# A change to a kernel

A Trainium2 kernel in raw Bass. Each change is traced through the code before it is run; then its result is given, and at the end why.

## The inputs

From the reference program:

~~~python
kernel_name = 'mk_gps_d2_gnn_r16_a26f34'
~~~

The reference program's inputs, by name, type and shape:

~~~text
x: float32 [3125, 256]
src: int32 [100000]
dst: int32 [100000]
edge_weight: float32 [100000]
L0_gnn_W_self: float32 [256, 256]
L0_gnn_W_neighbor: float32 [256, 256]
L0_gnn_bias: float32 [256]
L0_mix_W_qkv: float32 [256, 768]
L0_mix_b_qkv: float32 [768]
L0_mix_W_out: float32 [256, 256]
L0_mix_b_out: float32 [256]
L0_ffn_W1: float32 [256, 1024]
L0_ffn_b1: float32 [1024]
L0_ffn_Wg: float32 [1024, 8]
L0_ffn_bg: float32 [8]
L0_ffn_Wd: float32 [8, 1024, 256]
L0_ffn_bd: float32 [8, 256]
L1_gnn_weight: float32 [256, 256]
L1_gnn_bias: float32 [256]
L1_mix_Wq: float32 [256, 256]
L1_mix_bq: float32 [256]
L1_mix_Wk: float32 [256, 256]
L1_mix_bk: float32 [256]
L1_mix_Wv: float32 [256, 256]
L1_mix_bv: float32 [256]
L1_mix_Wo: float32 [256, 256]
L1_mix_bo: float32 [256]
L1_mix_W1: float32 [256, 1024]
L1_mix_b1: float32 [1024]
L1_mix_W2: float32 [1024, 256]
L1_mix_b2: float32 [256]
L1_mix_ln1_g: float32 [256]
L1_mix_ln1_b: float32 [256]
L1_mix_ln2_g: float32 [256]
L1_mix_ln2_b: float32 [256]
L1_ffn_Wg: float32 [256, 8]
L1_ffn_bg: float32 [8]
L1_ffn_W1: float32 [8, 256, 512]
L1_ffn_b1: float32 [8, 512]
L1_ffn_W2: float32 [8, 512, 256]
L1_ffn_b2: float32 [8, 256]
~~~

## The kernel

This version passes the check below. Parts that the changes do not touch are left out, as marked.

~~~python
import math
from contextlib import ExitStack
import concourse.bass as bass
from concourse import mybir
F32 = mybir.dt.float32
BF16 = mybir.dt.bfloat16
I32 = mybir.dt.int32
ALU = mybir.AluOpType
ACT = mybir.ActivationFunctionType
AX = mybir.AxisListType
N, E, D = 3125, 100000, 256
B = 125
NB = N // B
# ... lines 14 to 20 stand in the diff
H0, E0 = 1024, 8
# ... lines 22 to 28 left out
NS = NB // G
HALVES = ((0, 3 * B), (3 * B, G * B))
PT = 2 * B
MAXP = -(-N // PT)
CAP = N + PT
TAIL = G * B + PT
AB, P0 = 4, 9
AP = 4
ALL = tuple(range(GR))
LO, HI = ALL[:GR // 2], ALL[GR // 2:]
MID = {"rows": ((0, LO),), "heads": ((0, HI),), "norm": ((1, LO),), "hidden": ((1, HI),),
       "aggs": ((2, ALL),), "elu": ((3, LO),), "ranks": ((3, HI),)}
LAST = {"heads": ((0, ALL),), "norm": ((1, ALL),), "sums": ((2, ALL),)}
CSR = {3: (0,), 4: (1, 2), 5: (3, 4)}
NQ, NL = NS + 1, 3
ds = bass.ds
def take(eng, sem, n=1):
    eng.wait_ge(sem, n)
    eng.sem_clear(sem)
class Chain:
    def __init__(self, eng, sem):
        self.eng, self.sem, self.n = eng, sem, 0
# ... lines 51 to 54 left out
    def restart(self):
        if self.n:
            self.eng.sem_clear(self.sem)
        self.n = 0
def program(nc, a, out):
    ctx = ExitStack()
    with ctx:
        def sb(name, shape, dt=F32):
            return ctx.enter_context(nc.sbuf_tensor(name, shape, dt))
        def sem(name):
            return ctx.enter_context(nc.semaphore(name))
        def pair(name):
            return [sem(name + "0"), sem(name + "1")]
# ... lines 68 to 73 stand in the diff
        rows_a = nc.dram_tensor("rows_a", (N, 2 * D), F32).ap()
        rows_b = nc.dram_tensor("rows_b", (N, 3 * D), F32).ap()
        agg_rows0 = nc.dram_tensor("agg_rows0", (N, D), F32).ap()
        agg_rows1 = nc.dram_tensor("agg_rows1", (N, D + 1), F32).ap()
        rows_x = nc.dram_tensor("rows_x", (N, D), F32).ap()
        sorted_in = nc.dram_tensor("sorted_in", (E0 * CAP, D + 1), F32).ap()
        marks = nc.dram_tensor("marks", (4, D), F32).ap()
        expert_rows = nc.dram_tensor("expert_rows", (N, D), F32).ap()
        tile_min = nc.dram_tensor("tile_min", (TR, TC), F32).ap()
# ... lines 83 to 89 stand in the diff
        base = sb("base", [B, NB])
# ... lines 91 to 108 left out
        dst_tail = sb("dst_tail", [B, 1])
# ... lines 110 to 123 stand in the diff
        p_tab = sb("p_tab", [B, NB])
        ids_next, ids_held = sb("ids_next", [B, 2]), sb("ids_held", [B, 2])
        ids_cur = sb("ids_cur", [B, 2], I32)
# ... lines 127 to 139 left out
        adj = [w_adj[0:B, NB * 128 * i:NB * 128 * (i + 1)].rearrange("p (c d) -> p c d", c=NB) for i in range(2)]
# ... lines 141 to 143 left out
        w_h = sb("w_h", [128, KC, H0])
# ... lines 145 to 156 stand in the diff
        kvd = sb("kvd", [128, KC, 132])
# ... lines 158 to 168 left out
        def cut(at, n, parts=B):
            return arena[0:parts, at:at + n]
        row_a = cut(0, 2560).rearrange("p (i n) -> p i n", i=G)
        row_b = cut(2560, 3840).rearrange("p (i n) -> p i n", i=G)
        x1, f_out = (cut(n, 1280).rearrange("p (i n) -> p i n", i=G) for n in (6400, 8965))
# ... lines 174 to 185 left out
        n_big = cut(6400, 6400).rearrange("p (b d) -> p b d", b=NB)
        y_big = xg[0:B, 0:NB, 0:D]
# ... lines 188 to 196 stand in the diff
        b_tmp = agg_t[:, 0:D]
        agg_s = cut(10245, G * (D + 1)).rearrange("p (i n) -> p i n", i=G)
        kvf = cut(17800, 512, 128)
# ... lines 200 to 228 left out
        seen_in = [sem(f"edge_windows_loaded{g}") for g in range(NS)]
# ... lines 230 to 239 stand in the diff
        tail_full, tail_free, tail_oh_full = sem("tail_rows_full"), sem("tail_free"), sem("tail_onehot_full")
        pool_s = sem("pool_steps")
        agg_full, agg_free = sem("agg_ps_full"), sem("agg_ps_free")
        t_act, t_free = pair("turned_ps_full"), pair("turned_ps_free")
        h_act, h_dve, h_free = pair("hidden_ps_full"), pair("proj_ps_full"), pair("hidden_ps_free")
        y_dve, y_free = pair("y_ps_full"), pair("y_ps_free")
# ... lines 246 to 268 left out
        yout_full, ids_full, ids_free = pair("results_full"), sem("next_ids_full"), sem("next_ids_free")
# ... lines 270 to 292 left out
        def flat(ap):
            return ap.rearrange("p a d -> p (a d)")
# ... lines 295 to 421 left out
        def _(pool):
# ... lines 423 to 458 left out
            pool.sem_inc(xf_full, 1)
            tiles = a["dst"].rearrange("(t e) -> t e", e=B)
            for b in range(NB):
                pool.indirect_dma_start(near_i[:, b, :], None, tiles,
                                        bass.IndirectOffsetOnAxis(ap=first_i[:, b:b + 1], axis=0)).then_inc(near_in, 16)
            take(pool, first_rows)
            for g in range(NS):
                for i in range(G):
                    b = G * g + i
                    pool.indirect_dma_start(
                        seen[g][:, i, :, :].rearrange("p a k -> p (a k)").bitcast(I32), None, a["windows"],
                        bass.IndirectOffsetOnAxis(ap=first_i[:, b:b + 1], axis=0)).then_inc(seen_in[g], 16)
            for j in range(2):
# ... lines 472 to 486 stand in the diff
                with pool.Fori(0, n) as c:
                    at = nc.s_assert_within(pool.snap(lo + c), 0, NT - 1,
                                            skip_runtime_bounds_check_because="a block's last tile lies inside the list")
                    take(pool, tail_free)
                    pool.dma_start(edge_tail[:, :], a["edges"][ds(at * B, B), :]).then_inc(tail_in, 16)
                    pool.wait_ge(tail_in, pool.snap((before + begin + c + 1) * 16))
# ... lines 493 to 527 left out
            def scatter(n, src):
                take(pool, pos_full)
                for k in range(n):
                    for i in range(G):
                        pool.indirect_dma_start(
                            sorted_in, bass.IndirectOffsetOnAxis(ap=pos_cur[:, k, i:i + 1], axis=0),
                            src[:, i, :], None).then_inc(scattered, 16)
            def zero_tails(layer):
                take(pool, tails_known)
                for e in range(E0):
                    tail = pool.value_load(tail_tab[0:1, e:e + 1], min_val=CAP * e, max_val=CAP * e + N - G * B)
                    pool.dma_start(sorted_in[ds(tail, TAIL), :].rearrange("(i p) d -> p i d", p=B),
                                   pad_rows[:, :].unsqueeze(1).to_broadcast([B, TAIL // B, D + 1])).then_inc(tails_stored, 16)
# ... lines 541 to 547 stand in the diff
                gather(0, b, feat0, 0)
            pool.wait_ge(graph_done, 1)
# ... lines 550 to 554 left out
            pool.wait_ge(rowx_free, 16)
# ... lines 556 to 565 stand in the diff
                gather(1, b, feat1, total)
            pool.wait_ge(graph_done, 2)
# ... lines 568 to 573 left out
        def _(pe):
            def mm(o, w, r, first, last, check=True):
                return pe.matmul(o, w, r, start=first, stop=last, skip_group_check=not check)
            def zero(ps, cols, start, stop):
                return mm(ps[:, 0:cols], zero_w[:, :], zero_r[:, 0:cols], start, stop, False)
# ... lines 579 to 590 left out
                    pe.sem_clear(t_full)
# ... lines 592 to 598 stand in the diff
            for r in range(KC):
                for c in range(KC):
                    last = turn(ps_y[0], 128 * (KC * r + c), wqkvs[:, r, 2 * D + 128 * c:2 * D + 128 * c + 128], 128)
            last.then_inc(w_prep_ps, 1)
            take(pe, w_prep)
            for r in range(KC):
                for c in range(KC):
                    mm(ps_y[1][:, D * r:D * r + D], t4f[:, 128 * (KC * r + c):128 * (KC * r + c) + 128],
                       wo[:, c, :], c == 0, c == KC - 1)
            for c in range(KC):
# ... lines 609 to 651 stand in the diff
                    with pe.Fori(0, n) as c:
                        take(pe, tail_oh_full)
                        pe.wait_ge(tail_full, pe.snap((before + begin + c + 1) * 16))
                        if layer == 0:
                            mm(ps_agg[0:B, 260:260 + NB], row_tail[:, :], col_tail[:, :], False, False, False)
# ... lines 657 to 672 stand in the diff
                    for half, (lo, hi) in enumerate(HALVES):
                        take(pe, h_free[half])
# ... lines 675 to 677 left out
                        last.then_inc(h_act[half], 1)
# ... lines 679 to 684 left out
            def ranks():
# ... lines 686 to 690 left out
                mm(ps_t[0][0:B, E0 * G:E0 * G + E0], ones[0:B, 0:B], cum[:, G - 1, :], True, True).then_inc(ps_full, 1)
# ... lines 692 to 728 left out
            for s in range(NS):
                take(pe, v_full)
                turn_rows(y)
                for i in range(G):
# ... lines 733 to 740 left out
                    last.then_inc(y_dve[i % 2], 1)
# ... lines 742 to 755 left out
            zero(ps_kv, 512, False, True).then_inc(sums_full, 1)
# ... lines 757 to 759 left out
            mm(ps_t[0][:, 0:1], ones[0:B, :], covered[:, NB:NB + 1], True, True).then_inc(seen_ps, 1)
# ... lines 761 to 765 left out
            last.then_inc(y_dve[0], 1)
# ... lines 767 to 772 left out
            last.then_inc(y_dve[1], 1)
            pe.wait_ge(l_wh, 64)
# ... lines 775 to 781 stand in the diff
                    aggregate(q * 2 + j, j % 2, 0, 0)
            def layer0(s, more, final=False):
# ... lines 784 to 787 left out
                take(pe, v_full)
# ... lines 789 to 798 stand in the diff
                for i in range(G):
# ... lines 800 to 806 left out
            def project1(s):
                pe.wait_ge(nodes_full, s + 1)
                turn_rows(n_big[:, G * s:G * s + G, :])
                for i in range(G):
# ... lines 811 to 818 left out
                    last.then_inc(y_dve[i % 2], 1)
# ... lines 820 to 832 left out
            total = pe.value_load(cum_tab[0:1, NB:NB + 1], min_val=NB, max_val=MAXT * NB)
            for s in range(NS):
                project1(s)
# ... lines 836 to 843 stand in the diff
            aggregate(NQ - 1, (NQ - 1) % 2, 1, total)
# ... lines 845 to 847 left out
            def mixer(b, plan):
# ... lines 849 to 860 left out
                for i in range(G):
# ... lines 862 to 865 left out
                    last.then_inc(y_dve[i % 2], 1)
# ... lines 867 to 874 left out
                for i in range(G):
# ... lines 876 to 878 left out
                    last.then_inc(y_dve[i % 2], 1)
# ... lines 880 to 905 left out
        def _(act):
            chain = Chain(act, act_s)
            def copy_turned(n):
                for i in range(G):
# ... lines 910 to 912 left out
                    act.sem_inc(t_free[i % 2], 1)
# ... lines 914 to 921 left out
            def units(slot, n, b, func):
                for j in range(n):
                    for half, (lo, hi) in enumerate(HALVES):
                        take(act, h_act[half])
                        last = act.activation(ht[:, slot + j, lo:hi], ps_h[half][:, 0:hi - lo], func, bias=b(j))
                        if j < n - 1 or half == 0:
                            last.then_inc(h_free[half], 1)
                chain(last)
# ... lines 930 to 949 stand in the diff
                chain.restart()
            def keep_slots(groups):
                for g in groups:
                    for i in range(G):
                        n = G * g + i
# ... lines 955 to 961 stand in the diff
                    act.sem_inc(slot_used, 1)
# ... lines 963 to 966 left out
            def experts(layer, n, b):
                def copy_pair():
# ... lines 969 to 971 left out
                    act.sem_inc(t_free[0], 1)
# ... lines 973 to 1013 left out
                keep_slots(CSR.get(s, ()))
# ... lines 1015 to 1035 stand in the diff
                copy_turned(4)
                agg(1, LO)
# ... lines 1038 to 1061 left out
            with act.Fori(0, NS - 2) as s:
# ... lines 1063 to 1068 stand in the diff
                root(sd[:, :])
                messages(s)
            with act.Fori(0, NS) as s:
# ... lines 1072 to 1086 stand in the diff
                beside("rows", b, plan)
# ... lines 1088 to 1121 left out
        def _(dve):
# ... lines 1123 to 1127 left out
            def each(op, full, free):
                for i in range(G):
                    take(dve, full[i % 2])
                    last = op(i)
                    if i < G - 1:
                        last.then_inc(free[i % 2], 1)
                chain(last)
                dve.sem_inc(free[(G - 1) % 2], 1)
# ... lines 1136 to 1231 left out
            chain(dve.memset(st2[:, :], 0.0))
# ... lines 1233 to 1264 stand in the diff
                with dve.Fori(0, n):
# ... lines 1266 to 1271 left out
                    if layer == 0:
# ... lines 1273 to 1281 left out
                        ts(oh_tail[:, :], iota, dst_tail[:, 0:1], w_tail,
                           ALU.is_equal, ALU.mult).then_inc(tail_oh_full, 1)
                    else:
                        ts(oh_tail[:, :], iota, dst_tail[:, 0:1], None, ALU.is_equal).then_inc(tail_oh_full, 1)
# ... lines 1286 to 1304 left out
            def make_slots(groups):
                chain.restart()
                for g in groups:
# ... lines 1308 to 1324 left out
                    chain(tt(f3, f1, part(3), ALU.subtract))
# ... lines 1326 to 1335 stand in the diff
                take(dve, seen_ps)
                chain(ts(flag[:, 0:1], ps_t[0][:, 0:1], float(E), None, ALU.is_equal))
                dve.sem_inc(t_free[0], 1)
# ... lines 1339 to 1343 left out
                chain(dve.tensor_copy(tail_n[:, :], n_f[:, :]))
# ... lines 1345 to 1351 stand in the diff
            def running(masks):
# ... lines 1353 to 1362 left out
            def attend0(s, more):
                take(dve, xa_in, 32)
                dve.sem_inc(v_full, 1)
                for i in range(G):
                    take(dve, h_dve[i % 2])
                    tt(row_b[:, i, 0:512], ps_h[i % 2][0:B, :], bias0[:, 0:512], ALU.add).then_inc(h_free[i % 2], 1)
# ... lines 1369 to 1373 left out
                    if i < G - 1:
                        last.then_inc(y_free[i % 2], 1)
                chain(last)
                dve.sem_inc(y_free[0], 1)
# ... lines 1378 to 1403 left out
                dve.sem_inc(t_free[0], 1)
# ... lines 1405 to 1415 left out
            for c in range(KC):
                last = ts(kvf[:, D * c:D * c + D], ps_kv[:, D * c:D * c + D], st2[:, c:c + 1], 1.0 / math.sqrt(N),
# ... lines 1418 to 1424 stand in the diff
            dve.sem_inc(y_free[0], 1)
# ... lines 1426 to 1428 left out
            dve.sem_inc(y_free[1], 1)
            take(dve, rowa_free, 16)
# ... lines 1431 to 1444 stand in the diff
                chain(tt(lg[:, :, :], pr, cnt[:, :].unsqueeze(1).to_broadcast([B, G, E0]), ALU.add))
                chain(tt(cnt[:, :], cnt[:, :], ps_t[0][0:B, E0 * G:E0 * G + E0], ALU.add))
                dve.sem_inc(t_free[0], 1)
# ... lines 1448 to 1470 left out
            def experts(layer):
                for e in range(E0):
                    trips = dve.value_load(pair_tab[0:1, e:e + 1], min_val=1, max_val=MAXP)
                    first = dve.value_load(before_tab[0:1, e:e + 1], min_val=e, max_val=2 * N // PT + e)
                    dve.wait_ge(w_full[e % 2], loads(layer, e))
                    chain.restart()
                    with dve.Fori(0, trips) as t:
# ... lines 1478 to 1480 left out
                        for i in range(2):
                            dve.wait_ge(y_landed[layer][i], dve.snap((first + t + 1) * 16))
# ... lines 1483 to 1485 left out
                            dve.sem_inc(y_free[i], 1)
# ... lines 1487 to 1489 left out
                    if layer == 1 or e == E0 - 1:
                        for i in range(2):
                            dve.wait_ge(y_landed[layer][i], dve.snap((first + trips + 1) * 16))
# ... lines 1493 to 1495 left out
                dve.sem_inc(ids_free, 1)
# ... lines 1497 to 1516 stand in the diff
                landed = s * (16 * G) + 16
                dve.wait_ge(scattered, landed if isinstance(s, int) else dve.snap(landed))
# ... lines 1519 to 1527 stand in the diff
                chain(tt(lg[:, :, :], pg, bg_bc[:, :].unsqueeze(1).to_broadcast([B, G, 8]), ALU.add))
                dve.sem_inc(t_free[0], 1)
# ... lines 1530 to 1535 left out
                chain(tt(lt[:, :, :], lt[:, :, :], wide(st[:, 3, :]), ALU.mult))
# ... lines 1537 to 1550 stand in the diff
                h, n = h_big[:, at, :], n_big[:, at, :]
# ... lines 1552 to 1560 left out
            def project1(s):
                take(dve, k4_used)
                dve.memset(v1[:, :, :, 128:129], 1.0)
                for i in range(G):
                    take(dve, h_dve[i % 2])
                    tt(row_a[:, i, :], ps_h[i % 2][0:B, :], bias1[:, 0:512], ALU.add).then_inc(h_free[i % 2], 1)
# ... lines 1567 to 1569 left out
                    if i < G - 1:
                        last.then_inc(y_free[i % 2], 1)
                chain(last)
                dve.sem_inc(y_free[0], 1)
# ... lines 1574 to 1585 left out
                chain.restart()
# ... lines 1587 to 1592 stand in the diff
            root()
# ... lines 1594 to 1610 left out
            for h in range(4):
                p = slice(DH * h, DH * h + DH)
                kv = ps_kv[p, 0:258].rearrange("p (c n) -> p c n", c=KC)
# ... lines 1614 to 1635 stand in the diff
                beside("rows", s, plan)
                for i in range(G):
# ... lines 1638 to 1645 left out
                    if i < G - 1:
                        last.then_inc(h_free[i % 2], 1)
                chain(last)
                dve.sem_inc(h_free[0], 1)
# ... lines 1650 to 1664 left out
            def graph(s, plan):
# ... lines 1666 to 1673 left out
                chain(last)
# ... lines 1675 to 1681 stand in the diff
                dve.sem_inc(act_in, 1)
# ... lines 1683 to 1688 left out
                landed = s * (32 * G) + 16 * (NB + 1)
                dve.wait_ge(scattered, landed if isinstance(s, int) else dve.snap(landed))
# ... lines 1691 to 1697 left out
                dve.sem_inc(t_free[0], 1)
# ... lines 1699 to 1720 left out
def edge_rows(dst, src, weight):
    import numpy as np
    edges = np.stack([np.ascontiguousarray(v).view(np.int32) for v in (dst, src, weight)], axis=1)
    after = np.tile(np.array([[-1, 0, 0]], np.int32), (SL, 1))
    at = np.arange(0, E + 1, WS)[:, None] + np.arange(SL)[None, :]
# ... lines 1726 to 1744 left out
~~~

## The check

Each version is built for the chip and then run in the instruction-level simulator with its race detector on. The run must end, and the outputs must be finite and agree with the reference within bounds. A version can fail by a data race, a semaphore race, a deadlock, NaN or inf, wrong values, a read of memory that it has not written, or a refusal by the build. The simulator fills memory that was never written with NaN and refuses most reads of bytes that still belong to an earlier tile. The race detector takes semaphore waits and drains, with what follows from them, as order. Queue order serves between TensorE's matmuls and transposes, except in the row-tile case below; on another engine it does not order a compute instruction's write after an earlier compute instruction's read, whatever the distance. It also counts as data races, when nothing orders them, two engines on one PSUM bank and 32-partition quadrant, reads included; two matmuls from different row tiles of one tiling mode into one bank and quadrant; and two Pool instructions in which different Q7 cores both read or both write the same 16 partitions, the cores being counted from each operand's start partition. A wait on an engine's compute instruction covers its earlier compute instructions. Most reads of SBUF or PSUM bytes last written under another tensor's name are refused, padding included.

## Change 1, to the kernel above

~~~diff
--- before.py
+++ after.py
@@ -14,7 +14,8 @@
 KC = D // 128
 NT = E // B
 TR, TC = 100, NT // 100
-GR, GJ = 4, 8
+GR, GJ = 4, 16
+QJ = 4
 SL, WS = 64, 4
 HW = 2 * NB
 MAXT = NT
@@ -68,6 +69,7 @@
         banks = [ctx.enter_context(nc.psum_tensor(f"bank{i}", [128, 512], F32)) for i in range(8)]
         ps_agg, ps_kv = banks[0], banks[7]
         ps_t, ps_h, ps_y = banks[1:3], banks[3:5], banks[5:7]
+        ps_adj = (banks[7], banks[6])
         ps_u = (banks[3], banks[4], banks[2], banks[7])
         feat0 = nc.dram_tensor("feat0", (N, D), F32).ap()
         feat1 = nc.dram_tensor("feat1", (N, D), F32).ap()
@@ -83,7 +85,8 @@
         tile_max = nc.dram_tensor("tile_max", (TR, TC), F32).ap()
         block_lo = nc.dram_tensor("block_lo", (NB, 1), I32).ap()
         block_n = nc.dram_tensor("block_n", (NB, 1), I32).ap()
-        slots = nc.dram_tensor("slots", (NB * 128, 5 * SL), BF16).ap()
+        slots = nc.dram_tensor("slots", (NB * 128, 3 * SL), F32).ap()
+        counts = nc.dram_tensor("counts", (N, NB * 128), BF16).ap()
         ident = sb("ident", [128, 128])
         iota_all = sb("iota_all", [128, B])
         iota = iota_all[0:B, :]
@@ -110,14 +113,12 @@
         src_tail = sb("src_tail", [B, 4])
         xg = sb("xg", [B, NB + 1, D + 1])
         oh_tail, row_tail, col_tail = sb("oh_tail", [B, B]), sb("row_tail", [B, B]), sb("col_tail", [B, NB])
-        row_hot = sb("row_hot", [128, GR, B * 2 * GJ], BF16)
-        col_hot = sb("col_hot", [128, GR, HW * 2 * GJ], BF16)
-        row_hots = [row_hot[:, k, :].rearrange("p (r j) -> p r j", j=2 * GJ) for k in range(GR)]
-        col_hots = [col_hot[:, k, :].rearrange("p (c j) -> p c j", j=2 * GJ) for k in range(GR)]
+        row_hot = sb("row_hot", [128, 2, GJ, B])
+        count_a = sb("count_a", [128, NB * 64])
         ident_b = sb("ident_b", [128, 128], BF16)
         col_no = sb("col_no", [128, HW])
         covered, flag, first_f, first_i = (
-            sb("covered", [B, NB + 1]), sb("flag", [128, 3]), sb("first_f", [B, 3, NB]), sb("first_i", [B, NB], I32))
+            sb("covered", [B, NB + 1]), sb("flag", [128, 2]), sb("first_f", [B, 3, NB]), sb("first_i", [B, NB], I32))
         id_half = sb("id_half", [B, NB])
         inv_out = sb("inv_out", [B, NB])
         pos_cur = sb("pos_cur", [B, 2, G], I32)
@@ -145,12 +146,9 @@
         w_x = sb("w_x", [128, 8 * D])
         wqkvs = w_x[:, :].rearrange("p (c n) -> p c n", c=KC)
         w2m = w_x[:, :].rearrange("p (j n) -> p j n", j=JF)
-        wqkv1 = sb("wqkv1", [128, KC, 3 * D])
-        hot_tab = wqkv1[:, :, :].rearrange("p c n -> p (c n)")
-        row_no = hot_tab[:, 0:500].bitcast(BF16).rearrange("p (r j) -> p r j", j=GJ)
-        col_nos = hot_tab[:, 500:900].bitcast(BF16).rearrange("p (c j) -> p c j", j=2 * GJ)
-        slot_cur = [hot_tab[:, 900 + 160 * i:1060 + 160 * i].bitcast(BF16).rearrange("p (a j) -> p a j", j=SL)
-                    for i in range(2)]
+        w_qc = sb("w_qc", [128, NB * 64])
+        wqkv1 = w_qc[:, 0:KC * 3 * D].rearrange("p (c n) -> p c n", c=KC)
+        count_cur = [t[0:B, :].bitcast(BF16).rearrange("p (c d) -> p c d", c=NB) for t in (count_a, w_qc)]
         wn = sb("wn", [128, KC, D])
         wo = sb("wo", [128, KC, D])
         kvo = sb("kvo", [128, KC, D])
@@ -188,9 +186,9 @@
         slot_src = cut(15360, G * 5 * 3 * SL // 2).bitcast(BF16).rearrange("p (i a k) -> p i a k", i=G, a=5)
         t_near = cut(15360 - NT, NT)
         slot_f = [cut(10245 + G * SL * i, G * SL).rearrange("p (i k) -> p i k", i=G) for i in range(4)]
-        slot_out = [cut(11530 + 160 * i, 160, 128).bitcast(BF16) for i in range(2)]
-        wcol = [cut(2560 + 1200 * k, 1200, 128) if k < 3 else cut(8965, 1200, 128) for k in range(GR)]
-        wcol_hots = [w.bitcast(BF16).rearrange("p (n c j) -> p n c j", n=3, j=2 * GJ) for w in wcol]
+        slot_out = [cut(11530 + 192 * i, 192, 128) for i in range(2)]
+        slot_cur = [cut(8965 + 192 * i, 192, 128).rearrange("p (a j) -> p a j", j=SL) for i in range(2)]
+        col_hot = [cut(2560 + 1600 * k, 1600, 128).rearrange("p (j n) -> p j n", j=GJ) for k in range(2)]
         deg_all = cut(17800, NB * HW).rearrange("p (b n) -> p b n", b=NB)
         q1 = cut(2560, 1280).rearrange("p (i n) -> p i n", i=G)
         agg_t = sb("agg_t", [B, D + 1])
@@ -230,10 +228,13 @@
         slot_made, slot_used, slot_stored = sem("slots_made"), sem("slots_turned"), pair("slots_stored")
         all_seen, seen_ps = sem("edges_counted"), sem("edges_counted_ps")
         slot_in, slot_free = pair("slots_loaded"), pair("slots_used")
-        adj_ps_full, adj_ps_free = sem("adjacency_ps_full"), sem("adjacency_ps_free")
-        hot_full = [sem(f"hot_full{k}") for k in range(GR)]
-        hot_free = [sem(f"hot_free{k}") for k in range(GR)]
-        xf_full, graph_done, numbers_made = sem("features0_loaded"), sem("graph_summed"), sem("hot_numbers_made")
+        adj_ps_full, adj_ps_free = pair("adjacency_ps_full"), pair("adjacency_ps_free")
+        hot_full, hot_free = pair("hot_full"), pair("hot_free")
+        count_full, count_used, count_stored = pair("counts_full"), pair("counts_used"), pair("counts_stored")
+        counts_copied = sem("counts_copied")
+        counts_kept, count_in = sem("all_counts_stored"), pair("counts_loaded")
+        adj_in, adj_used = pair("adjacency_in"), pair("adjacency_used")
+        xf_full, graph_done, tables_free = sem("features0_loaded"), sem("graph_summed"), sem("projections_done")
         l_w1 = sem("w_qkv1_loaded")
         w_prep, w_prep_ps = sem("weights_prepared"), sem("weights_prepared_ps")
         tail_in, tail_known = sem("tail_edges_loaded"), sem("tail_edges_known")
@@ -472,15 +473,27 @@
                 pool.wait_ge(slot_stored[j], 16 * ((NB + 1 - j) // 2))
             pool.wait_ge(tables_loaded, 64)
             pool.wait_ge(feat0_stored, 80)
-            def slots_in(layer, b):
-                g = layer * NB + b
-                if g >= 2:
+            def slots_in(b):
+                if b >= 2:
                     take(pool, slot_free[b % 2])
                 pool.dma_start(slot_cur[b % 2].rearrange("p a j -> p (a j)"),
                                slots[b * 128:b * 128 + 128, :]).then_inc(slot_in[b % 2], 16)
+            def counts_in(b):
+                pool.dma_start(flat(count_cur[b % 2]), counts[b * B:b * B + B, :]).then_inc(count_in[b % 2], 16)
+            def adjacency_in(b):
+                pool.wait_ge(count_in[b % 2], 16 * (b // 2 + 1))
+                if b >= 2:
+                    take(pool, adj_used[b % 2])
+                pool.tensor_copy(adj[b % 2], count_cur[b % 2]).then_inc(counts_copied, 1)
+                take(pool, counts_copied)
+                pool.sem_inc(adj_in[b % 2], 1)
+                if b + 2 < NB:
+                    counts_in(b + 2)
             def gather(layer, b, feat, before):
-                if b + 2 < NB:
-                    slots_in(layer, b + 2)
+                if layer == 0 and b + 2 < NB:
+                    slots_in(b + 2)
+                if layer == 1 and b + 1 < NB:
+                    adjacency_in(b + 1)
                 lo = pool.value_load(lo_tab[0:1, b:b + 1], min_val=0, max_val=NT - 1)
                 n = pool.value_load(tail_n[0:1, b:b + 1], min_val=1, max_val=MAXT)
                 begin = pool.value_load(cum_tab[0:1, b:b + 1], min_val=0, max_val=MAXT * NB)
@@ -541,7 +554,7 @@
                 pool.wait_ge(tails_stored, 16 * E0 * (layer + 1))
             pool.wait_ge(tabs_ready, 1)
             for b in range(2):
-                slots_in(0, b)
+                slots_in(b)
             for b in range(NB):
                 if b >= P0 + AB and (b - P0) % AB == 0:
                     scatter(1, y_ids)
@@ -556,10 +569,12 @@
             pool.dma_start(h_big, by_part(rows_x)).then_inc(rowx_in, 16)
             expert_results(0)
             pool.wait_ge(msg_stored, 16 * NS)
-            take(pool, numbers_made)
             total = pool.value_load(cum_tab[0:1, NB:NB + 1], min_val=NB, max_val=MAXT * NB)
-            for b in range(2):
-                slots_in(1, b)
+            pool.wait_ge(counts_kept, 1)
+            counts_in(0)
+            take(pool, tables_free)
+            counts_in(1)
+            adjacency_in(0)
             for b in range(NB):
                 if b > NQ + AP and (b - NQ - 1) % AP == 0:
                     scatter(2, r_ids)
@@ -592,7 +607,7 @@
             def at(k, i):
                 return t4[:, k, B * i:B * i + B]
             pe.wait_ge(const_full, 1)
-            for s in hot_free + [tail_free, agg_free] + t_free + h_free + y_free:
+            for s in hot_free + [adj_ps_free[1], tail_free, agg_free] + t_free + h_free + y_free:
                 pe.sem_inc(s, 1)
             pe.wait_ge(l_w0, 112)
             take(pe, w_prep)
@@ -609,43 +624,46 @@
                 last = mm(ps_t[0][0:B, 0:D], bv_rows[:, c, :], wo[:, c, :], c == 0, c == KC - 1)
             last.then_inc(w_prep_ps, 1)
             take(pe, w_prep)
-            def adjacency(layer, k, half):
-                if half == 0:
-                    take(pe, hot_full[k])
-                take(pe, adj_ps_free)
-                for i in range(GJ):
-                    j = GJ * half + i
-                    if layer == 0:
-                        mm(ps_agg[0:B, 260:260 + HW], row_hots[k][:, :, j], col_hots[k][:, :, j], False, False, False)
-                    for n in range((3, 1)[layer]):
-                        col = col_hots[k] if layer else wcol_hots[k][:, n, :, :]
-                        last = mm(ps_kv[0:B, HW * i:HW * i + HW], row_hots[k][:, :, j], col[:, :, j],
-                                  n == 0, n == (2, 0)[layer])
-                last.then_inc(adj_ps_full, 1)
-                if half == 1:
-                    zero(ps_agg, 16, False, False).then_inc(hot_free[k], 1)
+            def adjacency(k, q):
+                x, y = row_hot[:, k % 2, :, :], col_hot[k % 2]
+                if q == 0:
+                    take(pe, hot_full[k % 2])
+                take(pe, adj_ps_free[q % 2])
+                for i in range(QJ):
+                    last = mm(ps_adj[q % 2][0:B, 2 * HW * i:2 * HW * i + 2 * HW], x[:, QJ * q + i, :], y[:, QJ * q + i, :],
+                              True, True)
+                last.then_inc(adj_ps_full[q % 2], 1)
+                if q == GJ // QJ - 1:
+                    zero(ps_agg, 16, False, False).then_inc(hot_free[k % 2], 1)
             def open_sums():
                 take(pe, agg_free)
-                zero(ps_agg, 260 + HW, True, False)
-            def first_adjacency(layer):
+                zero(ps_agg, 260 + NB, True, False)
+            def first_adjacency():
+                take(pe, y_free[1])
                 open_sums()
                 for k in ALL:
-                    for half in range(2):
-                        adjacency(layer, k, half)
+                    for q in range(GJ // QJ):
+                        adjacency(k, q)
             def aggregate(b, par, layer, before, groups=ALL, first=False, last=False):
                 cols = D + layer
                 if groups[0] == 0:
                     if not first:
                         open_sums()
-                    if last:
-                        take(pe, adj_ps_free)
+                    if layer == 1:
+                        take(pe, adj_in[par])
+                    elif last:
+                        for n in range(2):
+                            take(pe, adj_ps_free[n])
+                        pe.sem_inc(y_free[1], 1)
                 for k in groups:
-                    for half in range(2):
-                        g = 2 * k + half
-                        if not last:
-                            adjacency(layer, k, half)
-                        for c in range(3 * g, NB if g == 2 * GR - 1 else 3 * g + 3):
+                    for q in range(GJ // QJ):
+                        g = k * (GJ // QJ) + q
+                        if layer == 0 and not last:
+                            adjacency(k, q)
+                        for c in range(NB * max(g - 1, 0) // 15, NB * g // 15):
                             mm(ps_agg[0:B, 0:cols], adj[par][:, c, 0:B], xg[:, c, 0:cols], False, False, False)
+                if layer == 1 and groups[-1] == GR - 1:
+                    zero(ps_agg, 16, False, False).then_inc(adj_used[par], 1)
                 if groups[-1] == GR - 1:
                     begin = pe.value_load(cum_tab[0:1, ds(b, 1)], min_val=0, max_val=MAXT * NB)
                     n = pe.value_load(tail_n[0:1, ds(b, 1)], min_val=1, max_val=MAXT)
@@ -657,16 +675,16 @@
                         mm(ps_agg[0:B, 0:cols], oh_tail[:, :], xg[:, NB, 0:cols], False, False, False).then_inc(tail_free, 1)
                     if last:
                         zero(ps_agg, 16, False, False).then_inc(graph_done, 1)
-                    zero(ps_agg, 260 + HW, False, True).then_inc(agg_full, 1)
+                    zero(ps_agg, 260 + NB, False, True).then_inc(agg_full, 1)
             def turn_slots(groups):
                 for g in groups:
                     take(pe, slot_made)
                     for i in range(G):
                         take(pe, agg_free)
                         for n in range(5):
-                            o = ps_agg[:, SL * n:SL * n + SL]
-                            mm(o, slot_src[:, i, n, SL:3 * SL], ident_b[0:B, 0:SL], True, False)
-                            last = mm(o, slot_src[:, i, n, 0:2 * SL], ident_b[0:B, SL:2 * SL], False, True)
+                            o = ps_agg[:, SL * min(n, 2):SL * min(n, 2) + SL]
+                            mm(o, slot_src[:, i, n, SL:3 * SL], ident_b[0:B, 0:SL], n < 3, False)
+                            last = mm(o, slot_src[:, i, n, 0:2 * SL], ident_b[0:B, SL:2 * SL], False, n in (0, 1, 4))
                         last.then_inc(agg_full, 1)
             def hidden(w):
                 for j in range(w.shape[2] // 128):
@@ -775,7 +793,7 @@
             pe.wait_ge(l_l1, 16 * 4)
             pe.wait_ge(tabs_ready, 2)
             pe.wait_ge(xf_full, 16)
-            first_adjacency(0)
+            first_adjacency()
             aggregate(0, 0, 0, 0, first=True)
             with pe.Fori(0, P0 // 2) as q:
                 for j in (1, 2):
@@ -789,10 +807,10 @@
                 turn_rows(agg_s, row_a[:, :, D:2 * D])
                 for i in range(G):
                     turned(i)
-                    take(pe, y_free[i % 2])
+                    take(pe, y_free[0])
                     for k, w in enumerate((wn, wn, kvo, kvo)):
-                        last = mm(ps_y[i % 2][0:B, 0:D], at(k, i), w[:, k % 2, :], k == 0, k == 3)
-                    last.then_inc(y_dve[i % 2], 1)
+                        last = mm(ps_y[0][0:B, 0:D], at(k, i), w[:, k % 2, :], k == 0, k == 3)
+                    last.then_inc(y_dve[0], 1)
                 agg(1)
                 take(pe, v_full)
                 turn_rows(y)
@@ -836,8 +854,7 @@
             zero(ps_kv, 258, False, True).then_inc(sums_full, 1)
             pe.wait_ge(l_c, 16 * 7)
             pe.wait_ge(msg_full, NS)
-            first_adjacency(1)
-            aggregate(0, 0, 1, total, first=True)
+            aggregate(0, 0, 1, total)
             with pe.Fori(0, NQ // 2 - 1) as q:
                 for j in (1, 2):
                     aggregate(q * 2 + j, j % 2, 1, total)
@@ -930,20 +947,32 @@
                 act.sem_inc(h_free[1], 1)
                 act.sem_inc(ht_full[slot // 4], 1)
                 chain.restart()
-            def keep_adjacency(par, groups=ALL):
+            def keep_adjacency(par, groups=ALL, new=False):
+                wide = lambda t, g: t.rearrange("p c (h j) -> p j h c", h=2)[:, QJ * g:QJ * g + QJ, :, :]
+                if groups[0] == 0 and not new:
+                    take(act, count_stored[par], 16)
+                    take(act, count_used[par])
                 for k in groups:
-                    for half in range(2):
-                        g = 2 * k + half
-                        take(act, adj_ps_full)
-                        o = adj[par].rearrange("p c (h j) -> p j h c", h=2)[:, GJ * g:GJ * g + GJ, :, :]
-                        act.activation(o, ps_kv[0:B, 0:HW * GJ].rearrange("p (j h c) -> p j h c", j=GJ, h=2),
-                                       ACT.Copy).then_inc(adj_ps_free, 1)
+                    for q in range(GJ // QJ):
+                        g = k * (GJ // QJ) + q
+                        take(act, adj_ps_full[q % 2])
+                        ps = ps_adj[q % 2][0:B, 0:2 * HW * QJ].rearrange("p (j k h c) -> p j k h c", j=QJ, k=2, h=2)
+                        act.activation(wide(adj[par], g), ps[:, :, 0, :, :], ACT.Copy)
+                        last = act.activation(wide(count_cur[par], g), ps[:, :, 1, :, :], ACT.Copy)
+                        if g < 15:
+                            last.then_inc(adj_ps_free[q % 2], 1)
+                if groups[-1] == GR - 1:
+                    chain(last)
+                    act.sem_inc(adj_ps_free[1], 1)
+                    act.sem_inc(count_full[par], 1)
+            def keep_counts(b, par):
+                act.dma_start(counts[ds(b * B, B), :], flat(count_cur[par])).then_inc(count_stored[par], 16)
             def keep_aggregate(b, ap):
                 cols = ap.shape[1]
                 take(act, agg_full)
                 take(act, aggt_free, 16)
                 if cols == D:
-                    act.activation(deg_all[:, ds(b, 1), :].rearrange("p b n -> p (b n)"), ps_agg[0:B, 260:260 + HW], ACT.Copy)
+                    act.activation(deg_all[:, ds(b, 1), 0:NB].rearrange("p b n -> p (b n)"), ps_agg[0:B, 260:260 + NB], ACT.Copy)
                 chain(act.activation(agg_t[:, 0:cols], ps_agg[0:B, 0:cols], ACT.Copy))
                 act.sem_inc(agg_free, 1)
                 act.dma_start(ap[ds(b * B, B), :], agg_t[:, 0:cols]).then_inc(aggt_free, 16)
@@ -955,7 +984,7 @@
                         take(act, agg_full)
                         if n >= 2:
                             act.wait_ge(slot_stored[n % 2], 16 * (n // 2))
-                        chain(act.activation(slot_out[n % 2], ps_agg[:, 0:5 * SL], ACT.Copy))
+                        chain(act.activation(slot_out[n % 2], ps_agg[:, 0:3 * SL], ACT.Copy))
                         act.sem_inc(agg_free, 1)
                         act.dma_start(slots[128 * n:128 * n + 128, :], slot_out[n % 2]).then_inc(slot_stored[n % 2], 16)
                     chain.restart()
@@ -1015,21 +1044,23 @@
             keep_slots(CSR[NS])
             root(st2[:, 0:2])
             act.wait_ge(l_b1, 16)
-            def graph_rows(n, ap):
-                keep_adjacency(0)
-                keep_adjacency(1)
-                keep_aggregate(0, ap)
-                with act.Fori(0, n) as q:
-                    for j in (1, 2):
-                        keep_adjacency((j + 1) % 2)
-                        keep_aggregate(q * 2 + j, ap)
-            graph_rows(P0 // 2, agg_rows0)
+            for b in range(2):
+                keep_adjacency(b, new=True)
+                keep_counts(b, b)
+            keep_aggregate(0, agg_rows0)
+            with act.Fori(0, P0 // 2) as q:
+                for j in (1, 2):
+                    keep_adjacency((j + 1) % 2)
+                    keep_counts(q * 2 + j + 1, (j + 1) % 2)
+                    keep_aggregate(q * 2 + j, agg_rows0)
             step_ready()
             def layer0(s, more, last=False):
                 def agg(i, groups=ALL):
                     if i < more:
                         if not (last and i == more - 1):
                             keep_adjacency((P0 + i + 1) % 2, groups)
+                            if groups[-1] == GR - 1:
+                                keep_counts(s * AB + P0 + i + 1, (P0 + i + 1) % 2)
                         if groups[-1] == GR - 1:
                             keep_aggregate(s * AB + P0 + i, agg_rows0)
                 agg(0)
@@ -1063,6 +1094,9 @@
                 layer0(s, AB)
             layer0(NS - 2, AB, True)
             layer0(NS - 1, 0)
+            for i in range(2):
+                take(act, count_stored[i], 16)
+            act.sem_inc(counts_kept, 1)
             root(inv_out[:, :])
             experts(0, J0, lambda e, j: b1_col[:, j:j + 1])
             for s in range(NS):
@@ -1072,15 +1106,12 @@
                 project1(s)
             act.wait_ge(l_c, 16 * 7)
             act.wait_ge(l_l1, 16 * 4)
-            graph_rows(NQ // 2 - 1, agg_rows1)
-            keep_adjacency(NQ % 2)
-            keep_aggregate(NQ - 1, agg_rows1)
+            with act.Fori(0, NQ) as q:
+                keep_aggregate(q, agg_rows1)
             def beside(stage, b, plan, part=None):
                 for j, groups in plan.get(stage, ()):
                     half = len(groups) // 2
                     groups = groups if part is None else (groups[:half], groups[half:])[part]
-                    if not (plan is LAST and j == NL - 1):
-                        keep_adjacency((j + 1) % 2, groups)
                     if groups[-1] == GR - 1:
                         keep_aggregate(b + j, agg_rows1)
             def mixer(b, plan):
@@ -1233,32 +1264,36 @@
             dve.sem_inc(w_prep, 1)
             dve.sem_inc(xa_used, 1)
             chain.restart()
-            def onehots(b, layer, groups=ALL):
-                if not isinstance(b, tuple):
-                    b = (b // 2, b % 2)
-                chain.restart()
-                cur = slot_cur[b[1]]
+            def onehots(half, par, groups):
+                chain.restart()
+                cur = slot_cur[par]
                 for k in groups:
-                    take(dve, hot_free[k])
+                    take(dve, hot_free[k % 2])
                     if k == 0:
-                        landed = (b[0] + 1 + layer * ((NB + 1 - b[1]) // 2)) * 16
-                        dve.wait_ge(slot_in[b[1]], landed if isinstance(landed, int) else dve.snap(landed))
-                    j0 = 2 * GJ * k
-                    for h in range(2):
-                        tt(row_hots[k][:, :, GJ * h:GJ * h + GJ], row_no,
-                           cur[:, 1, j0 + GJ * h:j0 + GJ * h + GJ].unsqueeze(1).to_broadcast([128, B, GJ]), ALU.is_equal)
-                    last = tt(col_hots[k], col_nos,
-                              cur[:, 0, j0:j0 + 2 * GJ].unsqueeze(1).to_broadcast([128, HW, 2 * GJ]), ALU.is_equal)
-                    if layer == 0:
+                        landed = (half + 1) * 16
+                        dve.wait_ge(slot_in[par], landed if isinstance(landed, int) else dve.snap(landed))
+                    j0 = GJ * k
+                    src = [cur[:, n, j0:j0 + GJ].unsqueeze(2) for n in range(3)]
+                    tt(row_hot[:, k % 2, :, :], iota_all[:, :].unsqueeze(1).to_broadcast([128, GJ, B]),
+                       src[1].to_broadcast([128, GJ, B]), ALU.is_equal)
+                    chain(tt(col_hot[k % 2][:, :, HW:], col_no[:, :].unsqueeze(1).to_broadcast([128, GJ, HW]),
+                             src[0].to_broadcast([128, GJ, HW]), ALU.is_equal))
+                    last = tt(col_hot[k % 2][:, :, 0:HW], col_hot[k % 2][:, :, HW:], src[2].to_broadcast([128, GJ, HW]), ALU.mult)
+                    if k < GR - 1:
+                        last.then_inc(hot_full[k % 2], 1)
+                    else:
                         chain(last)
-                        for n in range(3):
-                            last = tt(wcol_hots[k][:, n, :, :], col_hots[k],
-                                      cur[:, 2 + n, j0:j0 + 2 * GJ].unsqueeze(1).to_broadcast([128, HW, 2 * GJ]), ALU.mult)
-                    last.then_inc(hot_full[k], 1)
-                    if k == GR - 1:
-                        chain(dve.tensor_copy(flag[0:1, 2:3], flag[0:1, 0:1]))
-                        dve.sem_inc(slot_free[b[1]], 1)
-                chain.restart()
+                        dve.sem_inc(hot_full[k % 2], 1)
+                        dve.sem_inc(slot_free[par], 1)
+                chain.restart()
+            def out_degrees(b, par):
+                take(dve, count_full[par])
+                chain(dve.tensor_reduce(deg_all[:, ds(b, 1), NB:].rearrange("p b n -> p (b n)"), count_cur[par], AX.X, ALU.add))
+                dve.sem_inc(count_used[par], 1)
+                chain.restart()
+            def graph_ahead(half, par, b):
+                onehots(half, par, HI)
+                out_degrees(b, 1 - par)
             def tails(b, layer):
                 n = dve.value_load(tail_n[0:1, ds(b, 1)], min_val=1, max_val=MAXT)
                 chain.restart()
@@ -1326,10 +1361,6 @@
                     chain(dve.tensor_copy(part(4), f3))
                     dve.sem_inc(slot_made, 1)
                     chain.restart()
-            def numbers():
-                dve.tensor_copy(row_no, iota_all[:, :].unsqueeze(2).to_broadcast([128, B, GJ]))
-                chain(dve.tensor_copy(col_nos, col_no[:, :].unsqueeze(2).to_broadcast([128, HW, 2 * GJ])))
-                chain.restart()
             def dense_or_tails():
                 chain(dve.tensor_reduce(covered[:, NB:NB + 1], covered[:, 0:NB], AX.X, ALU.add))
                 dve.sem_inc(all_seen, 1)
@@ -1345,7 +1376,7 @@
                 chain(dve.memset(cum_f[:, :], 0.0))
                 chain(dve.tensor_tensor_scan(cum_f[:, 1:NB + 1], ones[0:1, 0:NB], n_f[:, :], 0.0, ALU.mult, ALU.add))
                 chain(dve.tensor_copy(cum_tab[:, :], cum_f[:, :]))
-                numbers()
+                chain.restart()
                 dve.sem_inc(tabs_ready, 2)
             def wide(t):
                 return t.unsqueeze(2).to_broadcast([B, G, 8])
@@ -1418,7 +1449,7 @@
                           ALU.mult, ALU.mult)
             chain(last)
             dve.sem_inc(v_full, 1)
-            dve.sem_inc(adj_ps_free, 1)
+            dve.sem_inc(adj_ps_free[0], 1)
             dense_or_tails()
             take(dve, y_dve[0])
             chain(dve.tensor_copy(t4f, ps_y[0][:, :]))
@@ -1431,14 +1462,16 @@
             dve.sem_inc(rowa_used, 1)
             dve.wait_ge(l_wh, 64)
             dve.wait_ge(l_l1, 16 * 4)
-            onehots(0, 0)
-            onehots(1, 0)
+            onehots(0, 0, ALL)
+            onehots(0, 1, LO)
+            graph_ahead(0, 1, 0)
             tails(0, 0)
-            onehots(2, 0)
+            onehots(1, 0, LO)
             with dve.Fori(0, P0 // 2) as q:
                 for j in (1, 2):
+                    graph_ahead(q + (j + 1) // 2, (j + 1) % 2, q * 2 + j)
                     tails(q * 2 + j, 0)
-                    onehots((q + (j + 2) // 2, j % 2), 0)
+                    onehots(q + (j + 2) // 2, j % 2, LO)
             def positions(s, masks):
                 take(dve, ps_full)
                 pr = ps_t[0][0:B, 0:E0 * G].rearrange("p (i e) -> p i e", i=G)
@@ -1497,20 +1530,20 @@
                 if layer == 0:
                     dve.sem_inc(sorted_done, 1)
             def layer0(s, more, last=False):
-                def tail(i):
+                def hots(i):
                     if i < more:
+                        if not (last and i == more - 1):
+                            graph_ahead(s * (AB // 2) + (P0 + i + 1) // 2, (P0 + i + 1) % 2, s * AB + P0 + i)
                         tails(s * AB + P0 + i, 0)
-                def hots(i, groups=ALL):
-                    if i < more and not (last and i >= more - 2):
-                        onehots((s * (AB // 2) + (P0 + i + 2) // 2, (P0 + i) % 2), 0, groups)
-                tail(0)
+                        if not (last and i >= more - 2):
+                            onehots(s * (AB // 2) + (P0 + i + 2) // 2, (P0 + i) % 2, LO)
                 hots(0)
                 take(dve, rowa_in, 32)
                 dve.sem_inc(v_full, 1)
                 if not more:
                     ends()
                 take(dve, rowx_free, 16)
-                each(lambda i: tt(x1[:, i, :], ps_y[i % 2][0:B, 0:D], row_a[:, i, 0:D], ALU.add), y_dve, y_free)
+                each(lambda i: tt(x1[:, i, :], ps_y[0][0:B, 0:D], row_a[:, i, 0:D], ALU.add), y_dve[:1] * 2, y_free[:1] * 2)
                 dve.sem_inc(rowx_full, 1)
                 if not isinstance(s, int) or s < NS - 1:
                     dve.sem_inc(rowa_used, 1)
@@ -1519,9 +1552,7 @@
                 dve.tensor_copy(y_ids[:, :, D], id_tab[:, ds(s * G, G)])
                 norm(y, x1)
                 dve.sem_inc(v_full, 1)
-                tail(1)
                 hots(1)
-                tail(2)
                 hots(2)
                 take(dve, ps_full)
                 pg = ps_t[0][0:B, 0:8 * G].rearrange("p (i e) -> p i e", i=G)
@@ -1537,14 +1568,12 @@
                 first_max(lt[:, :, :], gate[:, :, :])
                 running(gate)
                 dve.sem_inc(v_full, 1)
-                tail(3)
+                hots(3)
                 chain(tt(lu[:, :, :], lt[:, :, :], gate[:, :, :], ALU.mult))
                 chain(dve.tensor_reduce(st[:, 0, :], lu[:, :, :], AX.X, ALU.add))
                 chain(dve.tensor_copy(p_tab[:, ds(s * G, G)], st[:, 0, :]))
                 chain(dve.tensor_copy(lu[:, :, :], gate[:, :, :]))
-                hots(3, LO)
                 positions(s, (lu[:, :, :],))
-                hots(3, HI)
                 chain.restart()
             def nodes1(s):
                 at = slice(G * s, G * s + G)
@@ -1587,6 +1616,7 @@
             with dve.Fori(0, NS - 2) as s:
                 layer0(s, AB)
             layer0(NS - 2, AB, True)
+            out_degrees(NB - 1, (NB - 1) % 2)
             layer0(NS - 1, 0)
             chain(dve.tensor_reduce(inv_out[:, :], deg_all.rearrange("p b (h c) -> p c (b h)", h=2), AX.X, ALU.add))
             chain(ts(inv_out[:, :], inv_out[:, :], 1.0, None, ALU.max))
@@ -1614,22 +1644,16 @@
                 dve.tensor_copy(kvd[p, :, DH * h:DH * h + DH], kv[:, :, DH * h:DH * h + DH])
                 last = dve.tensor_copy(kvd[p, :, 128 + h:129 + h], kv[:, :, 128:129])
             chain(last)
-            dve.sem_inc(adj_ps_free, 1)
-            numbers()
-            dve.sem_inc(numbers_made, 1)
-            onehots(0, 1)
-            onehots(1, 1)
+            dve.sem_inc(tables_free, 1)
+            chain.restart()
             for b in range(NQ):
                 tails(b, 1)
-                onehots(b + 2, 1)
             dve.wait_ge(l_c, 16 * 7)
             dve.wait_ge(l_bc, 16 * 7)
             def beside(stage, s, plan):
                 for j, groups in plan.get(stage, ()):
                     if groups[-1] == GR - 1:
                         tails(s * AP + NQ + j, 1)
-                    if plan is MID or j < NL - 2:
-                        onehots((s * (AP // 2) + NQ // 2 + (j + 2) // 2, j % 2), 1, groups)
             def mixer(s, plan):
                 take(dve, rowb_in, 16)
                 dve.sem_inc(v_full, 1)
@@ -1675,7 +1699,6 @@
                 dve.sem_inc(v_full, 1)
                 for j, groups in plan.get("aggs", ()):
                     tails(s * AP + NQ + j, 1)
-                    onehots((s * (AP // 2) + NQ // 2 + (j + 2) // 2, j % 2), 1, groups)
                 each(lambda i: tt(row_a[:, i, 0:D], ps_y[i % 2][0:B, 0:D], bc[:, 0, :], ALU.add), y_dve, y_free)
                 dve.sem_inc(aggs_used, 1)
                 chain(ts(row_a[:, :, D:2 * D], row_a[:, :, 0:D], 0.0, None, ALU.min))
~~~

### Trace

1. Hunks in order.
- `GJ` 8→16, `QJ = 4`; `ps_adj` = banks 7 and 6 (`ps_kv`, `ps_y[1]`).
- `slots` becomes F32, 3·SL wide; new DRAM `counts`.
- `row_hot` becomes F32 with two buffers; new `count_a` and `w_qc`, with `wqkv1` inside `w_qc`. `slot_cur`, `slot_out`, `col_hot` sit in the arena.
- Semaphores: pairs for `adj_ps_*`, `hot_*`, `count_*`, `adj_in`, `adj_used`; also `counts_copied`, `counts_kept`, `tables_free`.
- Pool: slots load in layer 0 only; layer 1 loads counts and copies them to `adj`.
- PE: new `adjacency`, `aggregate`, `turn_slots`; the layer 0 projection uses only `ps_y[0]`.
- ACT: two evacuations per quarter, `keep_counts`, layer 1 only `keep_aggregate`.
- DVE: new `onehots`, `out_degrees`, `graph_ahead`; layer 1 one-hots removed.

2. Turned slots. For n=0..4 the column slot is `min(n, 2)`, so the three bf16 weight parts land at columns 128:192. Start is set for n<3 and stop for n in (0,1,4), so parts 3 and 4 add onto part 2. The Trainium skill's PSUM page says `first_mm` clears the whole bank's bits. The start of n=2 clears bits of columns 0:128, whose sums are already finished. Evacuation of 3·64=192 fp32 matches `slots` and `slot_out`. Closed.

3. Shapes. `col_hot[k]` is 16·100=1600 floats: 2560..4160 and 4160..5760, inside the old `wcol` reach of 6160. One quarter writes 4·100=400 columns, under 512. `slot_cur` takes 8965..9349, inside the old `wcol[3]` range 8965..10165; `slot_f` begins at 10245. `slot_cur` is now filled by DMA after `tabs_ready`, which DVE raises after the kv sums. Other users of that range are partly left out. Named SBUF: old 16000+6400+6144, new 16000+6400+6400, about 256 bytes more; the total cannot be formed.

4. Does every quarter reach the right place? `wide` takes j = 4g..4g+3 of 64, for g=0..15, both h, so all 128 columns of `adj` and `count_cur` are written. The PSUM view `(j k h c)` has k=0 weighted and k=1 plain, matching `col_hot[:, :, 0:HW]` (multiplied) and `[:, :, HW:]`. Layer 1 formerly used unweighted `col_hots`; it now uses the plain counts. They are small integers, exact in bf16.

5. Does PE read `adj[b]` before ACT finishes it? Range for g=0 is 0..0, for g=1 0..1, for g=15 23..25, so all 25 chunks occur once. At g=1 PE has taken `adj_ps_free[0]` (block b's g=14) and `[1]` (g=15), the latter raised after `chain(last)`. In the `last` call both are taken first. Closed.

6. Bank 6. `first_adjacency` takes `y_free[1]`; the last aggregate returns it after both `adj_ps_free` takes. Between, the projection uses `ps_y[0]`, and DVE's `each` gets `y_dve[:1] * 2`, ending on `free[0]`. The five rounds balance. Bank 7 is released by DVE's `adj_ps_free[0]` after `chain(last)` on `kvf`.

7. DVE indices. Start: block 0 ALL, block 1 LO, then `graph_ahead(0, 1, 0)`: block 1 HI and degrees of 0. At q=0, j=1: block 2 HI, degrees 1, tails 1, block 3 LO. At q=3, j=2: block 9 HI, degrees 8, block 10 LO. In `layer0(0)`, i=0: half 5 parity 0 = block 10 HI, degrees 9 parity 1, block 11 LO. At s=3: i=1 makes block 24 LO, i=2 makes 24 HI and degrees 23, i=3 only tails 24; then `out_degrees(24, 0)`. Every block occurs once.

8. Deadlock in the split? ACT does `agg(1, LO)` before the later norm work; it needs block 11's LO hots, made in `hots(0)`, and `count_used[1]` from block 9, also in `hots(0)`. PE then waits at k=2 for `hots(1)`, whose norm does not need PE further. In `hots(3)` the LO of the next block needs PE through its k=3, but a tail of two or more trips before `positions` already needed PE past that. Hidden PE lines around `ranks` cannot be read; nothing printed closes a cycle.

9. Hot buffers. DVE takes `hot_free[k % 2]`, PE returns it by the `zero` after the group's matmuls. `hot_full` comes from the last product, or after `chain` for k=3. A wait on it covers the earlier row write. Slots: `gather(0, b)` takes `slot_free[b % 2]`, raised with block b's k=3; the load of b+2 follows, and `landed` is 16·(half+1). For HI, k=0 was waited earlier on the same engine.

10. Count buffers. ACT rewrites `count_cur[par]` after `count_stored` and `count_used`. Two blocks with `new=True`, then each block takes one of each; 25 blocks end with one pending store per parity, taken before `counts_kept`. Is DRAM `counts` read too early? Pool waits `counts_kept`, so no.

11. Degrees. `deg_all[..., 0:NB]` receives tail counts from columns 260:285, opened by `zero(ps_agg, 260 + NB, True, False)`; `[..., NB:]` receives the sum over 128 destinations. The final reduce over (b h) adds both. The output is fp32. The first write overlaps old `kvf`, after DVE took `y_dve` of the preparation products.

12. Layer 1. Pool waits `tables_free` before `counts_in(1)` overwrites `wqkv1`; DVE raises it after the kv sums, hence after the projections. `adjacency_in(b)` waits 16·(b//2+1), takes `adj_used` for b≥2, copies, waits `counts_copied`, raises `adj_in`, then reloads. `gather(1, b)` needs PE's `adj_used` of b−1, raised before that block's tail, while Pool has already served that tail. For b=24 nothing more is loaded. The copy is SBUF to SBUF, legal on GpSimd.

13. Chain counts in loops. In ACT's `Fori(0, P0 // 2)`, `keep_adjacency` adds one step, `keep_aggregate` another, then restarts. The new `act.Fori(0, NQ)` enters straight after the `Fori` over `project1`; a nonzero count there would hang trip two. A chain inside that repeated body must return to its starting state, normally zero; its lines are left out.

14. Does the load of `wqkv1` overwrite block 23's count store still in flight? `count_cur[1]` is in `w_qc`, and its final store is waited only at ACT's end of layer 0. The waits of the loading queue are left out. If it waited only on `graph_done`, DVE's read would be ordered through tails 24; whether the DMA read would be is not traced here. This stays an open risk, not a shown fault.

15. Weighing. Indices, counts, PSUM ownership and most buffer reuse close on printed lines. The riskiest new access is `count_cur[1]` inside `w_qc`; its layer 1 reuse is closed by `take(pool, tables_free)`, its layer 0 end rests on unseen load waits. The forecast is a pass, with a data race as the main alternative.

Verdict before the run: it passes the check (chance of passing: 63 in 100).

### Result

The version passed the check. It also gave the right result on a Trainium2 chip.

## Why change 1 passed

A near version failed with a semaphore race:

~~~text
SemaphoreRace: PE (I-9486) clears semaphore 154:adjacency_in0 from 1 to 0 and is not ordered after Pool (I-2858)'s wait for it >= 1, which this update can make false again: on hardware the wait may pass before that, after it, or never.
~~~

From that version to this one:

~~~diff
--- before.py
+++ after.py
@@ -232,4 +232,5 @@
         hot_full, hot_free = pair("hot_full"), pair("hot_free")
         count_full, count_used, count_stored = pair("counts_full"), pair("counts_used"), pair("counts_stored")
+        counts_copied = sem("counts_copied")
         counts_kept, count_in = sem("all_counts_stored"), pair("counts_loaded")
         adj_in, adj_used = pair("adjacency_in"), pair("adjacency_used")
@@ -484,9 +485,8 @@
                 if b >= 2:
                     take(pool, adj_used[b % 2])
-                pool.tensor_copy(adj[b % 2], count_cur[b % 2]).then_inc(adj_in[b % 2], 1)
+                pool.tensor_copy(adj[b % 2], count_cur[b % 2]).then_inc(counts_copied, 1)
+                take(pool, counts_copied)
+                pool.sem_inc(adj_in[b % 2], 1)
                 if b + 2 < NB:
-                    if b >= 2:
-                        pass
-                    pool.wait_ge(adj_in[b % 2], 1)
                     counts_in(b + 2)
             def gather(layer, b, feat, before):
~~~

The easiest place to break is Pool's hand-over in `adjacency_in`. The copy into `adj[b % 2]` has two dependants. PE needs it finished before its matmuls, and Pool must not refill `count_cur[b % 2]` with `counts_in(b + 2)` while the copy may still be reading.

The near version served both with one semaphore. The copy raised `adj_in[b % 2]`, Pool did `pool.wait_ge(adj_in[b % 2], 1)` before `counts_in(b + 2)`, and PE did `take(pe, adj_in[par])`, which waits and clears. Nothing ordered PE's clear after Pool's wait. PE could clear 1 to 0 before Pool had looked, which is exactly the pair in the message: PE I-9486 clears `adjacency_in0`, Pool I-2858 waits for it >= 1.

This version gives each semaphore one waiter. The copy raises `counts_copied`; Pool alone waits for it and clears it with `take(pool, counts_copied)`. Only then does `pool.sem_inc(adj_in[b % 2], 1)` signal PE, the only engine that waits on `adj_in`. Pool's take also proves the copy complete, so the sequencer increment is a true completion signal and the refill is safe. The next raise of the same parity follows `take(pool, adj_used[b % 2])`, which PE raises after its clear. The rule, that a clear must be ordered after every wait it can make false, comes from the message.

The trace in hindsight. The forecast was right. Step 12 is the deciding one: it lists the copy, the wait on `counts_copied`, the raise of `adj_in` and the reload in order, but never asks who else waits on `adj_in`, so the semaphore risk is passed over, not argued.

Step 12's guard for `counts_in(1)` also holds: `tables_free` is raised after the kv sums, which follow the projections.

Step 8's "PE then waits at k=2 for `hots(1)`" is true: `hots(1)` begins with `graph_ahead`, whose `onehots` uses `HI`, groups 2 and 3.



Steps 8, 13 and 14 rested on left-out lines; the result settles them for this version.

To carry over. When one completion semaphore is both waited for by its own engine and taken with a clear by another, check that the clear is ordered after the other wait; otherwise give each waiter its own semaphore.
